# A change to a kernel

A Trainium2 kernel in raw Bass. Each change is traced through the code before it is run; then its result is given, and at the end why.

## The inputs

From the reference program:

~~~python
kernel_name = 'mk_adaln_ffn_d1_seqx_r8_919c57'
~~~

The reference program's inputs, by name, type and shape:

~~~text
x: float32 [16, 128, 128]
fside_Bx1x1024x16_0: float32 [16, 1, 128, 16]
cond_1024: float32 [16, 128]
L0_cond_W: float32 [128, 128]
L0_cond_fc_bias: float32 [128]
L0_ffn_gate_w: float32 [16, 128]
L0_ffn_up_w: float32 [16, 512, 128]
L0_ffn_up_b: float32 [16, 512]
L0_ffn_gw: float32 [16, 512, 128]
L0_ffn_gb: float32 [16, 512]
L0_ffn_down_w: float32 [16, 128, 512]
L0_ffn_down_b: float32 [16, 128]
L0_ffn_sh_gate_w: float32 [256, 128]
L0_ffn_sh_up_w: float32 [256, 128]
L0_ffn_sh_down_w: float32 [128, 256]
~~~

## The kernel

This version passes the check below.

~~~python
from contextlib import ExitStack
import concourse.bass as bass
from concourse import mybir
ALU = mybir.AluOpType
ACT = mybir.ActivationFunctionType
AX_X = mybir.AxisListType.X
F32 = mybir.dt.float32
BF16 = mybir.dt.bfloat16
I32 = mybir.dt.int32
P = 128
B = 16
T = B * P
R = 16
E = 16
CAP = T * 2 // E
CT = CAP // P
F = 512
FC = F // P
SH = 256
SC = SH // P
K = P // E
CH = T // K
HB = CH // P
ROW = P + E
UPPER = [4.0 ** (6 - n) for n in range(7)]
LOWER = [4.0 ** (7 - n) / 65536 for n in range(8)]
STEPS = len(UPPER) + len(LOWER)
C_WT, C_COND, C_FCB, C_GATE, C_ID, C_J, C_UNIT = 0, 128, 144, 145, 385, 513, 514
C_NEXT = C_UNIT + 3 * STEPS
C_N = C_NEXT + 3 * STEPS
WARM = 10
SEARCHED = 13
GATE_AT = P - E
B_ONES, B_HALF, B_LOW, B_IOTA = 0, P, 2 * P, 3 * P
B_BLK = B_IOTA + P * B
B_N = B_BLK + E * B
S_G, S_U, S_D = 0, SH, 2 * SH
S_N = 3 * SH
G_G, G_U, G_GB, G_UB = 0, F, 2 * F, 2 * F + FC
G_N = 2 * F + 2 * FC
def moe_program(nc, xT, x, fsT, cf, cb, shw, wgu, wd, down_b, out):
    ctx = ExitStack()
    with ctx:
        def sb(name, shape, dt=F32):
            return ctx.enter_context(nc.sbuf_tensor(name, shape, dt))
        def sem(name):
            return ctx.enter_context(nc.semaphore(name))
        table = nc.dram_tensor("h_and_scores", (T, ROW), F32, kind="Internal").ap()
        xT_sb = sb("xT_sb", [P, B, P])
        x_sb = sb("x_sb", [P, B, P])
        fsT_sb = sb("fsT_sb", [R, B, P])
        cf_sb = sb("cf_sb", [P, C_N])
        cb_sb = sb("cb_sb", [P, B_N], BF16)
        sh_sb = sb("sh_sb", [P, S_N])
        db_sb = sb("db_sb", [P, E, P])
        wgu_sb = [sb(f"wgu{i}", [P, G_N]) for i in range(2)]
        wd_sb = [sb(f"wd{i}", [P, FC, P]) for i in range(2)]
        biasT = sb("biasT", [P, B])
        weff = sb("weff", [P, B, P])
        hT = sb("hT", [P, T])
        hrow = sb("hrow", [P, B, ROW])
        score = sb("score", [P, CH])
        cand = sb("cand", [P, 3])
        place = sb("place", [P, 1])
        place4 = sb("place4", [P, 1])
        passed = sb("passed", [P, 3])
        fine = sb("fine", [P, CH])
        signs = sb("signs", [P, CH])
        low_half = sb("low_half", [P, CH])
        hits = sb("hits", [P, 3, CH])
        cnt = sb("cnt", [P, 3], BF16)
        warm = sb("warm", [P, 512], BF16)
        spare = sb("spare", [P, 2])
        rank_cnt = sb("rank_cnt", [P, 3], BF16)
        offs = sb("offs", [P, 2])
        above = sb("above", [P, CH])
        equal = sb("equal", [P, CH])
        zeros = sb("zeros", [P, CH])
        rank_a = sb("rank_a", [P, CH])
        rank_b = sb("rank_b", [P, CH])
        slot = sb("slot", [P, CH])
        second = sb("second", [P, E, B])
        row_of = sb("row_of", [P, E, B], BF16)
        parts = sb("parts", [P, CT, 2, E, B], BF16)
        sh_silu = sb("sh_silu", [P, SH])
        sh_up = sb("sh_up", [P, SH])
        sh_act = sb("sh_act", [P, SH])
        sh_y = sb("sh_y", [P, P])
        first = sb("first", [P, B, P])
        onehot = [sb(f"onehot{i}", [P, P, B], BF16) for i in range(2)]
        parts_of = [sb(f"parts_of{i}", [P, 2 * CT, B], BF16) for i in range(2)]
        idx_all = sb("idx_all", [P, E, CT], I32)
        idx_g = [sb(f"idx_g{i}", [P, CT], I32) for i in range(2)]
        idx_s = [sb(f"idx_s{i}", [P, CT], I32) for i in range(2)]
        rows = [sb(f"rows{i}", [P, CT, ROW]) for i in range(2)]
        weight = sb("weight", [P, E, CT])
        xinT = [sb(f"xinT{i}", [P, CAP]) for i in range(2)]
        silu = sb("silu", [P, FC, CAP])
        act_sb = [sb(f"act{i}", [P, FC, CAP]) for i in range(2)]
        y_raw = sb("y_raw", [P, CT, P])
        y_sb = [sb(f"y{i}", [P, CT, P]) for i in range(2)]
        bank = [ctx.enter_context(nc.psum_tensor(f"bank{i}", [P, 512], F32)) for i in range(8)]
        WT = cf_sb[:, C_WT:C_WT + P]
        ident = cf_sb[:, C_ID:C_ID + P]
        token = cf_sb[:, C_J:C_J + 1]
        ones = cb_sb[:, B_ONES:B_ONES + P]
        half = cb_sb[:, B_HALF:B_HALF + P]
        halves = score[:].bitcast(mybir.dt.uint16).rearrange("p (c two) -> p c two", two=2)
        lower = cb_sb[:, B_LOW:B_LOW + P]
        iota = cb_sb[:, B_IOTA:B_IOTA + P * B].rearrange("p (m b) -> p m b", b=B)
        block_at = cb_sb[:, B_BLK:B_BLK + E * B].rearrange("p (e b) -> p e b", b=B)
        ld_fs, ld_cf, ld_cb, warm_ready = sem("ld_fs"), sem("ld_cf"), sem("ld_cb"), sem("warm_ready")
        ld_x = [sem(f"ld_x{g}") for g in range(4)]
        ld_sh, ld_xrow, ld_db = sem("ld_sh"), sem("ld_xrow"), sem("ld_db")
        ld_wgu = [sem(f"ld_wgu{i}") for i in range(2)]
        ld_wd = [sem(f"ld_wd{i}") for i in range(2)]
        bias_ready, lowrank_ready, weff_ready = sem("bias_ready"), sem("lowrank_ready"), sem("weff_ready")
        y_ready, h_ready, hrow_T, hrow_ready = sem("y_ready"), sem("h_ready"), sem("hrow_T"), sem("hrow_ready")
        logits_ready, score_ready, scoreT, hscore_ready = (
            sem("logits_ready"), sem("score_ready"), sem("scoreT"), sem("hscore_ready"))
        counted, counted_act, summed, cand_ready, fine_ready, low_ready = (
            sem("counted"), sem("counted_act"), sem("summed"), sem("cand_ready"), sem("fine_ready"), sem("low_ready"))
        sh_gu, sh_silu_ready, sh_up_ready, sh_act_ready, sh_down, sh_y_ready, first_ready = (
            sem("sh_gu"), sem("sh_silu_ready"), sem("sh_up_ready"), sem("sh_act_ready"), sem("sh_down"),
            sem("sh_y_ready"), sem("first_ready"))
        rank_counted, offs_ready, slot_ready, slotT, chain = (
            sem("rank_counted"), sem("offs_ready"), sem("slot_ready"), sem("slotT"), sem("chain"))
        parts_ready, pool_turn, second_ready = sem("parts_ready"), sem("pool_turn"), sem("second_ready")
        table_done = [sem(f"table_done{i}") for i in range(2)]
        first_done = [sem(f"first_done{i}") for i in range(2)]
        onehot_ready, idx_summed, idx_ready = sem("onehot_ready"), sem("idx_summed"), sem("idx_ready")
        gathered = [sem(f"gathered{i}") for i in range(2)]
        scattered = [sem(f"scattered{i}") for i in range(2)]
        xin_T, xin_ready = sem("xin_T"), sem("xin_ready")
        gu_ready, silu_ready, act_ready = sem("gu_ready"), sem("silu_ready"), sem("act_ready")
        down_ready, y_read, y_done = sem("down_ready"), sem("y_read"), sem("y_done")
        def loads(s, e):
            return e // 2 * s + s
        UNROLL = 4
        TURNS = (E - 4) // UNROLL
        block = ctx.enter_context(nc.Block())
        @block.sync
        def _(sp):
            sp.dma_start(fsT_sb[:], fsT).then_inc(ld_fs, 16)
            sp.dma_start(cf_sb[:], cf).then_inc(ld_cf, 16)
            for g in range(4):
                sp.dma_start(xT_sb[:, 4 * g:4 * g + 4, :], xT[:, 4 * g:4 * g + 4, :]).then_inc(ld_x[g], 16)
            sp.dma_start(sh_sb[:], shw).then_inc(ld_sh, 16)
            sp.dma_start(x_sb[:], x).then_inc(ld_xrow, 16)
            for e in range(2):
                sp.dma_start(wgu_sb[e][:], wgu[e]).then_inc(ld_wgu[e], 16)
                sp.dma_start(wd_sb[e][:], wd[e]).then_inc(ld_wd[e], 16)
            sp.wait_ge(hrow_ready, 4)
            sp.wait_ge(hscore_ready, 1)
            trows = table.rearrange("(b p) c -> p b c", p=P)
            for n in range(2):
                sp.dma_start(trows[:, 8 * n:8 * n + 8, :], hrow[:, 8 * n:8 * n + 8, :]).then_inc(table_done[n], 16)
            orows = out.rearrange("b p c -> p b c")
            for n in range(2):
                sp.wait_ge(first_ready, 8 * n + 8)
                sp.dma_start(orows[:, 8 * n:8 * n + 8, :], first[:, 8 * n:8 * n + 8, :]).then_inc(first_done[n], 16)
            def load_gu(e, p):
                sp.wait_ge(act_ready, e * FC - FC)
                sp.dma_start(wgu_sb[p][:], wgu[bass.ds(e, 1)].rearrange("o p c -> (o p) c")).then_inc(ld_wgu[p], 16)
            def load_d(e, p):
                sp.wait_ge(down_ready, e - 1)
                sp.dma_start(wd_sb[p][:], wd[bass.ds(e, 1)].rearrange("o p c d -> (o p) c d")).then_inc(ld_wd[p], 16)
            with sp.Fori(0, (E - 2) // 2) as i:
                for u in range(2):
                    load_gu(i * 2 + (2 + u), u)
                    load_d(i * 2 + (2 + u), u)
            for s in scattered:
                sp.wait_ge(s, 16 * CT * E // 2)
        @block.tensor
        def _(pe):
            pe.wait_ge(warm_ready, 1)
            for _ in range(WARM):
                pe.matmul(bank[7][:, :], warm[:, 0:P], warm[:], start=True, stop=True)
            def low_rank(g):
                for n in range(4):
                    f = fsT_sb[:, 4 * g + n, :]
                    mm = pe.matmul(bank[g][:, n * P:(n + 1) * P], f, f, start=True, stop=True)
                mm.then_inc(lowrank_ready, 1)
            def project(g):
                pe.wait_ge(weff_ready, g + 1)
                pe.wait_ge(ld_x[g], 16)
                for n in range(4):
                    mm = pe.matmul(bank[4 + g][:, n * P:(n + 1) * P], weff[:, 4 * g + n, :],
                                   xT_sb[:, 4 * g + n, :], start=True, stop=True)
                mm.then_inc(y_ready, 1)
            def logits(g):
                for k in range(g * 4 // HB, (g + 1) * 4 // HB):
                    pe.wait_ge(h_ready, max(HB * (k + 1), 4))
                    at = C_GATE + GATE_AT - E * k
                    mm = pe.matmul(bank[4][:, 0:CH], cf_sb[:, at:at + P], hT[:, k * CH:(k + 1) * CH],
                                   start=(k == 0), stop=(k == K - 1))
                if g == 3:
                    mm.then_inc(logits_ready, 1)
            def h_rows(g):
                for b in range(4 * g, 4 * g + 4):
                    tr = pe.transpose(bank[g][:, b % 4 * P:(b % 4 + 1) * P], hT[:, b * P:(b + 1) * P], ident)
                tr.then_inc(hrow_T, 1)
            pe.wait_ge(ld_fs, 16)
            low_rank(0)
            low_rank(1)
            project(0)
            low_rank(2)
            project(1)
            low_rank(3)
            project(2)
            pe.wait_ge(ld_cf, 16)
            logits(0)
            project(3)
            h_rows(0)
            for g in range(1, 4):
                logits(g)
                h_rows(g)
            def shared_in(t):
                if t:
                    pe.wait_ge(sh_up_ready, t)
                for c in range(2 * SC):
                    mm = pe.matmul(bank[1][:, c * P:(c + 1) * P], sh_sb[:, c * P:(c + 1) * P],
                                   hT[:, t * P:(t + 1) * P], start=True, stop=True)
                mm.then_inc(sh_gu, 1)
            def shared_out(t):
                pe.wait_ge(sh_act_ready, t + 1)
                if t:
                    pe.wait_ge(sh_y_ready, t)
                for c in range(SC):
                    mm = pe.matmul(bank[2][:, 0:P], sh_act[:, c * P:(c + 1) * P],
                                   sh_sb[:, S_D + c * P:S_D + (c + 1) * P], start=(c == 0), stop=(c == SC - 1))
                mm.then_inc(sh_down, 1)
            def sum_counts(n):
                pe.wait_ge(counted, n + 1)
                pe.matmul(bank[0][:, 0:2], ones, cnt[:, 0:2], start=True, stop=True)
                pe.wait_ge(counted_act, n + 1)
                pe.matmul(bank[0][:, 2:3], half, cnt[:, 2:3], start=True, stop=True).then_inc(summed, 1)
            pe.wait_ge(ld_cb, 16)
            pe.wait_ge(ld_sh, 16)
            pe.wait_ge(hrow_ready, 3)
            pe.wait_ge(score_ready, 1)
            for h in range(HB):
                tr = pe.transpose(bank[5][:, h * P:(h + 1) * P], score[:, h * P:(h + 1) * P], ident)
            tr.then_inc(scoreT, 1)
            for n in range(STEPS):
                sum_counts(n)
                if n < SEARCHED:
                    shared_in(n)
                    if n:
                        shared_out(n - 1)
            shared_in(SEARCHED)
            shared_out(SEARCHED - 1)
            pe.wait_ge(rank_counted, 1)
            pe.matmul(bank[0][:, 8:10], lower, rank_cnt[:, 1:3], start=True, stop=False)
            pe.matmul(bank[0][:, 8:10], ones, rank_cnt[:, 0:2], start=False, stop=True).then_inc(offs_ready, 1)
            shared_in(SEARCHED + 1)
            shared_out(SEARCHED)
            pe.wait_ge(slot_ready, 1)
            for h in range(HB):
                tr = pe.transpose(bank[3][:, h * P:(h + 1) * P], slot[:, h * P:(h + 1) * P], ident)
            tr.then_inc(slotT, 1)
            for t in range(SEARCHED + 2, B):
                shared_in(t)
                shared_out(t - 1)
            shared_out(B - 1)
            def sum_indices(e, p, ahead):
                pe.wait_ge(onehot_ready, e + 1)
                if ahead:
                    pe.wait_ge(idx_ready, e)
                for b in range(B):
                    mm = pe.matmul(bank[0][:, 0:2 * CT], onehot[p][:, :, b], parts_of[p][:, :, b],
                                   start=(b == 0), stop=(b == B - 1))
                mm.then_inc(idx_summed, 1)
            def transpose_rows(e, p, ahead):
                pe.wait_ge(gathered[p], loads(16 * CT, e))
                if ahead:
                    pe.wait_ge(xin_ready, e)
                for c in range(CT):
                    tr = pe.transpose(bank[3][:, c * P:(c + 1) * P], rows[p][:, c, 0:P], ident)
                tr.then_inc(xin_T, 1)
            def gate_up(e, p, ahead):
                pe.wait_ge(xin_ready, e + 1)
                pe.wait_ge(ld_wgu[p], loads(16, e))
                for f in range(FC):
                    if ahead:
                        pe.wait_ge(act_ready, e * FC + (f + 1 - FC))
                    pe.matmul(bank[4 + f][:, 0:CAP], wgu_sb[p][:, G_G + f * P:G_G + (f + 1) * P], xinT[p][:],
                              start=True, stop=True)
                    pe.matmul(bank[4 + f][:, CAP:2 * CAP], wgu_sb[p][:, G_U + f * P:G_U + (f + 1) * P],
                              xinT[p][:], start=True, stop=True).then_inc(gu_ready, 1)
            def down(e, p, ahead):
                pe.wait_ge(act_ready, e * FC + FC)
                pe.wait_ge(ld_wd[p], loads(16, e))
                if ahead:
                    pe.wait_ge(y_read, e)
                for c in range(CT):
                    for f in range(FC):
                        mm = pe.matmul(bank[2][:, c * P:(c + 1) * P], act_sb[p][:, f, c * P:(c + 1) * P],
                                       wd_sb[p][:, f, :], start=(f == 0), stop=(f == FC - 1))
                mm.then_inc(down_ready, 1)
            def expert(e, p):
                transpose_rows(e + 1, 1 - p, True)
                gate_up(e, p, True)
                sum_indices(e + 3, 1 - p, True)
                down(e - 1, 1 - p, True)
            pe.wait_ge(parts_ready, 3)
            for e in range(3):
                sum_indices(e, e % 2, e > 0)
            transpose_rows(0, 0, False)
            transpose_rows(1, 1, True)
            gate_up(0, 0, False)
            sum_indices(3, 1, True)
            pe.wait_ge(sh_y_ready, B)
            with pe.Fori(0, TURNS) as i:
                for u in range(UNROLL):
                    expert(i * UNROLL + (1 + u), (1 + u) % 2)
            for e in range(E - 3, E):
                if e + 1 < E:
                    transpose_rows(e + 1, 1 - e % 2, True)
                gate_up(e, e % 2, True)
                down(e - 1, 1 - e % 2, True)
            down(E - 1, 1, True)
        @block.scalar
        def _(act):
            act.dma_start(cb_sb[:], cb).then_inc(ld_cb, 16)
            act.dma_start(db_sb[:], down_b.partition_broadcast(P)).then_inc(ld_db, 16)
            act.wait_ge(warm_ready, 1)
            act.activation(spare[:, 0:1], warm[:, 0:1], ACT.Gelu)
            act.wait_ge(bias_ready, 1)
            for b in range(B):
                if b % 4 == 0:
                    act.wait_ge(y_ready, b // 4 + 1)
                act.activation(hT[:, b * P:(b + 1) * P], bank[4 + b // 4][:, b % 4 * P:(b % 4 + 1) * P],
                               ACT.Gelu, bias=biasT[:, b:b + 1]).then_inc(h_ready, 1)
            act.wait_ge(logits_ready, 1)
            act.activation(score[:], bank[4][:, 0:CH], ACT.Sigmoid).then_inc(score_ready, 1)
            act.wait_ge(score_ready, 1)
            def second_part():
                act.wait_ge(second_ready, 1)
                act.activation(parts[:, 1, 0], second[:], ACT.Copy, scale=token).then_inc(parts_ready, 1)
            def count_third(n):
                act.wait_ge(cand_ready, n + 1)
                if n:
                    act.wait_ge(summed, n)
                if n == len(UPPER):
                    act.wait_ge(fine_ready, 1)
                with nc.allow_low_precision(reason="integers up to 256"):
                    act.activation(signs[:], halves[:, :, 1] if n < len(UPPER) else fine[:], ACT.Sign,
                                   bias=cand[:, 2:3], accum_out=cnt[:, 2:3]).then_inc(counted_act, 1)
            def shared_read(t):
                act.wait_ge(sh_gu, t + 1)
                if t:
                    act.wait_ge(sh_act_ready, t)
                act.activation(sh_silu[:], bank[1][:, 0:SH], ACT.Silu).then_inc(sh_silu_ready, 1)
                act.activation(sh_up[:], bank[1][:, SH:2 * SH], ACT.Copy).then_inc(sh_up_ready, 1)
            def shared_y(t):
                act.wait_ge(sh_down, t + 1)
                if t:
                    act.wait_ge(first_ready, t)
                act.activation(sh_y[:], bank[2][:, 0:P], ACT.Copy).then_inc(sh_y_ready, 1)
            count_third(0)
            act.activation(spare[:, 1:2], warm[:, 0:1], ACT.Silu)
            act.activation(low_half[:], halves[:, :, 0], ACT.Copy, scale=1.0 / 65536).then_inc(low_ready, 1)
            for n in range(1, STEPS):
                count_third(n)
                t = n - 1
                if t < SEARCHED:
                    shared_read(t)
                    if t:
                        shared_y(t - 1)
                if n == 1:
                    act.wait_ge(scoreT, 1)
                    act.activation(hrow[:, :, P:ROW].rearrange("p (k h) e -> p h k e", h=HB),
                                   bank[5][:, 0:CH].rearrange("p (h k e) -> p h k e", h=HB, k=K), ACT.Copy
                                   ).then_inc(hscore_ready, 1)
            for t in range(SEARCHED, B):
                shared_read(t)
                shared_y(t - 1)
                if t == SEARCHED + 1:
                    second_part()
            shared_y(B - 1)
            def read_rows(e, p, ahead):
                act.wait_ge(gathered[p], loads(16 * CT, e))
                act.activation(weight[:, bass.ds(e, 1), :].rearrange("p o c -> p (o c)"),
                               rows[p][:, :, bass.ds(P + e, 1)].rearrange("p c o -> p (c o)"), ACT.Copy)
                act.wait_ge(xin_T, e + 1)
                if ahead:
                    act.wait_ge(gu_ready, e * FC - FC)
                act.activation(xinT[p][:], bank[3][:, 0:CAP], ACT.Copy).then_inc(xin_ready, 1)
            def silus(e, p, ahead):
                for f in range(FC):
                    act.wait_ge(gu_ready, e * FC + (f + 1))
                    if ahead:
                        act.wait_ge(act_ready, e * FC + (f + 1 - FC))
                    act.activation(silu[:, f, :], bank[4 + f][:, 0:CAP], ACT.Silu,
                                   bias=wgu_sb[p][:, G_GB + f:G_GB + f + 1]).then_inc(silu_ready, 1)
            act.wait_ge(ld_wgu[0], 16)
            read_rows(0, 0, False)
            read_rows(1, 1, False)
            silus(0, 0, False)
            with act.Fori(0, TURNS) as i:
                for u in range(UNROLL):
                    e = i * UNROLL + (1 + u)
                    read_rows(e + 1, u % 2, True)
                    act.wait_ge(ld_wgu[1 - u % 2], loads(16, e))
                    silus(e, 1 - u % 2, True)
            for e in range(E - 3, E):
                if e + 1 < E:
                    read_rows(e + 1, (e + 1) % 2, True)
                act.wait_ge(ld_wgu[e % 2], loads(16, e))
                silus(e, e % 2, True)
        @block.gpsimd
        def _(pool):
            pool.wait_ge(ld_xrow, 16)
            def shared_mul(t, ahead):
                pool.wait_ge(sh_up_ready, t + 1)
                if ahead:
                    pool.wait_ge(sh_down, t)
                pool.tensor_tensor(sh_act[:], sh_silu[:], sh_up[:], ALU.mult).then_inc(sh_act_ready, 1)
            def add_x(t):
                pool.wait_ge(sh_y_ready, t + 1)
                pool.tensor_tensor(first[:, bass.ds(t, 1), :].rearrange("p o c -> p (o c)"), sh_y[:],
                                   x_sb[:, bass.ds(t, 1), :].rearrange("p o c -> p (o c)"), ALU.add
                                   ).then_inc(first_ready, 1)
            shared_mul(0, False)
            with pool.Fori(1, SEARCHED + 2) as i:
                shared_mul(i, True)
                add_x(i - 1)
            pool.wait_ge(second_ready, 1)
            pool.wait_ge(ld_cb, 16)
            pool.tensor_tensor(parts[:, 1, 1], second[:], block_at, ALU.mult).then_inc(parts_ready, 1)
            with pool.Fori(SEARCHED + 2, B) as i:
                shared_mul(i, True)
                add_x(i - 1)
            add_x(B - 1)
            def gather(e, p, ahead):
                pool.wait_ge(idx_ready, e + 1)
                if ahead:
                    pool.wait_ge(xin_ready, e - 1)
                pool.sem_inc(pool_turn, 1)
                for c in range(CT):
                    pool.indirect_dma_start(rows[p][:, c, :], None, table,
                                            bass.IndirectOffsetOnAxis(ap=idx_g[p][:, c:c + 1], axis=0)
                                            ).then_inc(gathered[p], 16)
            def scatter(e, p):
                pool.wait_ge(y_done, e + 1)
                pool.wait_ge(scattered[1 - p], (e + 1) // 2 * (16 * CT))
                pool.sem_inc(pool_turn, 1)
                for c in range(CT):
                    pool.indirect_dma_start(out.rearrange("b p c -> (b p) c"),
                                            bass.IndirectOffsetOnAxis(ap=idx_s[p][:, c:c + 1], axis=0),
                                            y_sb[p][:, c, :], None, compute_op=ALU.add
                                            ).then_inc(scattered[p], 16)
            for n in range(2):
                pool.wait_ge(table_done[n], 16)
            gather(0, 0, False)
            gather(1, 1, False)
            gather(2, 0, True)
            gather(3, 1, True)
            for n in range(2):
                pool.wait_ge(first_done[n], 16)
            with pool.Fori(0, TURNS) as i:
                for u in range(UNROLL):
                    gather(i * UNROLL + (4 + u), u % 2, True)
                    scatter(i * UNROLL + u, u % 2)
            for e in range(E - 4, E):
                scatter(e, e % 2)
        @block.vector
        def _(dve):
            linked = [0]
            def link(ins):
                linked[0] += 1
                ins.then_inc(chain, 1)
                dve.wait_ge(chain, linked[0])
            dve.memset(warm[:], 0.0).then_inc(warm_ready, 1)
            dve.memset(zeros[:], 0.0)
            dve.memset(rank_cnt[:], 0.0)
            dve.wait_ge(ld_cf, 16)
            dve.tensor_scalar(biasT[:], cf_sb[:, C_COND:C_COND + B], cf_sb[:, C_FCB:C_FCB + 1], None, ALU.add
                              ).then_inc(bias_ready, 1)
            for g in range(4):
                dve.wait_ge(lowrank_ready, g + 1)
                dve.scalar_tensor_tensor(weff[:, 4 * g:4 * g + 4, :],
                                         bank[g][:, :].rearrange("p (b o) -> p b o", b=4), 1.0 / (P * R),
                                         WT[:, None, :].broadcast_to([P, 4, P]), ALU.mult, ALU.add
                                         ).then_inc(weff_ready, 1)
            for g in range(4):
                dve.wait_ge(hrow_T, g + 1)
                dve.tensor_copy(hrow[:, 4 * g:4 * g + 4, 0:P], bank[g][:, :].rearrange("p (b o) -> p b o", b=4)
                                ).then_inc(hrow_ready, 1)
            link(dve.tensor_copy(cand[:], cf_sb[:, C_NEXT:C_NEXT + 3]))
            dve.engine_nop().then_inc(cand_ready, 1)
            dve.wait_ge(ld_cb, 16)
            dve.wait_ge(score_ready, 1)
            for n in range(STEPS):
                upper = n < len(UPPER)
                data = halves[:, :, 1] if upper else fine[:]
                first_step = n in (0, len(UPPER))
                last_step = n in (len(UPPER) - 1, STEPS - 1)
                for j in range(2):
                    c = dve.tensor_scalar(hits[:, j, :], data, cand[:, j:j + 1], -CH / 2, ALU.is_ge, ALU.add,
                                          accum_out=cnt[:, j:j + 1])
                c.then_inc(counted, 1)
                if not first_step:
                    link(dve.tensor_scalar(place4[:], place[:], 4.0, None, ALU.mult))
                dve.wait_ge(summed, n + 1)
                link(dve.tensor_scalar(passed[:], bank[0][:, 0:3], float(CAP - T // 2),
                                       0.0 if first_step else place4[:], ALU.is_ge, ALU.add,
                                       accum_out=place[:]))
                if not last_step:
                    unit = C_UNIT + 3 * n
                    nxt = C_NEXT + 3 * (n + 1)
                    dve.scalar_tensor_tensor(cand[:], cf_sb[:, unit:unit + 3], place[:],
                                             cf_sb[:, nxt:nxt + 3], ALU.mult, ALU.add).then_inc(cand_ready, 1)
                    dve.wait_ge(cand_ready, n + 2)
                elif upper:
                    dve.wait_ge(low_ready, 1)
                    dve.scalar_tensor_tensor(fine[:], halves[:, :, 1], place[:], low_half[:], ALU.subtract,
                                             ALU.add).then_inc(fine_ready, 1)
                    nxt = C_NEXT + 3 * (n + 1)
                    dve.tensor_copy(cand[:], cf_sb[:, nxt:nxt + 3]).then_inc(cand_ready, 1)
                    dve.wait_ge(cand_ready, n + 2)
            link(dve.tensor_scalar(place4[:], place[:], LOWER[-1], None, ALU.mult))
            dve.tensor_scalar(above[:], fine[:], place4[:], None, ALU.is_gt)
            link(dve.tensor_scalar(equal[:], fine[:], place4[:], None, ALU.is_equal))
            dve.tensor_tensor_scan(rank_a[:], above[:], zeros[:], 0.0, ALU.add, ALU.add)
            link(dve.tensor_tensor_scan(rank_b[:], equal[:], zeros[:], 0.0, ALU.add, ALU.add))
            dve.tensor_copy(rank_cnt[:, 1:2], rank_a[:, CH - 1:CH])
            dve.tensor_copy(rank_cnt[:, 2:3], rank_b[:, CH - 1:CH]).then_inc(rank_counted, 1)
            dve.wait_ge(offs_ready, 1)
            link(dve.tensor_copy(offs[:], bank[0][:, 8:10]))
            dve.scalar_tensor_tensor(above[:], rank_a[:], offs[:, 0:1], above[:], ALU.add, ALU.mult)
            link(dve.scalar_tensor_tensor(equal[:], rank_b[:], offs[:, 1:2], equal[:], ALU.add, ALU.mult))
            dve.tensor_tensor(slot[:], above[:], equal[:], ALU.add).then_inc(slot_ready, 1)
            dve.wait_ge(slotT, 1)
            at = bank[3][:, 0:CH].rearrange("p (b e) -> p e b", e=E)
            link(dve.tensor_scalar(second[:], at, float(P), None, ALU.is_gt))
            dve.engine_nop().then_inc(second_ready, 1)
            dve.scalar_tensor_tensor(row_of[:], second[:], -float(P), at, ALU.mult, ALU.add)
            dve.tensor_scalar(parts[:, 0, 0], at, float(P), token, ALU.is_le, ALU.mult)
            link(dve.scalar_tensor_tensor(parts[:, 0, 1], at, float(P), block_at, ALU.is_le, ALU.mult))
            dve.engine_nop().then_inc(parts_ready, 1)
            def one_hot(e, p, ahead):
                if ahead:
                    dve.wait_ge(idx_summed, e - 1)
                dve.tensor_copy(parts_of[p][:], parts[:, :, :, bass.ds(e, 1), :].rearrange("p n q o b -> p (n q o) b"))
                dve.tensor_tensor(onehot[p][:], iota, row_of[:, bass.ds(e, 1), :].broadcast_to([P, P, B]),
                                  ALU.is_equal).then_inc(onehot_ready, 1)
            def indices(e, p, ahead):
                dve.wait_ge(idx_summed, e + 1)
                if ahead:
                    dve.wait_ge(gathered[p], loads(16 * CT, e - 2))
                pair = bank[0][:, 0:2 * CT].rearrange("p (n q) -> p n q", q=2)
                with nc.allow_low_precision(reason="token numbers"):
                    dve.tensor_reduce(idx_all[:, bass.ds(e, 1), :].rearrange("p o c -> p (o c)"), pair, AX_X,
                                      ALU.add)
                    dve.tensor_reduce(idx_g[p][:], pair, AX_X, ALU.add).then_inc(idx_ready, 1)
            def gated(e, p, ahead):
                if ahead:
                    dve.wait_ge(down_ready, e - 1)
                for f in range(FC):
                    dve.wait_ge(silu_ready, e * FC + (f + 1))
                    dve.scalar_tensor_tensor(act_sb[p][:, f, :], bank[4 + f][:, CAP:2 * CAP],
                                             wgu_sb[p][:, G_UB + f:G_UB + f + 1], silu[:, f, :],
                                             ALU.add, ALU.mult).then_inc(act_ready, 1)
            def weighted(e, p):
                dve.wait_ge(down_ready, e + 1)
                dve.wait_ge(y_done, e)
                dve.tensor_tensor(y_raw[:], bank[2][:, 0:CT * P].rearrange("p (c d) -> p c d", c=CT),
                                  db_sb[:, bass.ds(e, 1), :].broadcast_to([P, CT, P]), ALU.add
                                  ).then_inc(y_read, 1)
                dve.wait_ge(scattered[p], e // 2 * (16 * CT))
                dve.tensor_copy(idx_s[p][:], idx_all[:, bass.ds(e, 1), :].rearrange("p o c -> p (o c)"))
                dve.wait_ge(y_read, e + 1)
                for c in range(CT):
                    last = dve.tensor_scalar(y_sb[p][:, c, :], y_raw[:, c, :],
                                             weight[:, bass.ds(e, 1), c], None, ALU.mult)
                last.then_inc(y_done, 1)
            dve.wait_ge(parts_ready, 3)
            one_hot(0, 0, False)
            one_hot(1, 1, False)
            indices(0, 0, False)
            one_hot(2, 0, True)
            indices(1, 1, False)
            dve.wait_ge(ld_db, 16)
            dve.wait_ge(ld_wgu[0], 16)
            one_hot(3, 1, True)
            indices(2, 0, True)
            gated(0, 0, False)
            indices(3, 1, True)
            with dve.Fori(0, TURNS) as i:
                for u in range(UNROLL):
                    e = i * UNROLL + (1 + u)
                    p = (1 + u) % 2
                    one_hot(e + 3, 1 - p, True)
                    dve.wait_ge(ld_wgu[p], loads(16, e))
                    gated(e, p, True)
                    indices(e + 3, 1 - p, True)
                    weighted(e - 1, 1 - p)
            for e in range(E - 3, E):
                dve.wait_ge(ld_wgu[e % 2], loads(16, e))
                gated(e, e % 2, True)
                weighted(e - 1, 1 - e % 2)
            weighted(E - 1, 1)
def kernel(x, fside_Bx1x1024x16_0, cond_1024, L0_cond_W, L0_cond_fc_bias, L0_ffn_gate_w, L0_ffn_up_w, L0_ffn_up_b,
           L0_ffn_gw, L0_ffn_gb, L0_ffn_down_w, L0_ffn_down_b, L0_ffn_sh_gate_w, L0_ffn_sh_up_w, L0_ffn_sh_down_w):
    import ml_dtypes
    import numpy as np
    import concourse.bacc as bacc
    from concourse.bass_utils import run_bass_kernel_spmd
    f32 = np.float32
    p = np.arange(P)
    cf = np.zeros((P, C_N), f32)
    cf[:, C_WT:C_WT + P] = np.transpose(L0_cond_W)
    cf[:, C_COND:C_COND + B] = np.transpose(cond_1024)
    cf[:, C_FCB] = L0_cond_fc_bias
    cf[:, C_GATE + GATE_AT:C_GATE + GATE_AT + E] = np.transpose(L0_ffn_gate_w)
    cf[:, C_ID:C_ID + P] = np.eye(P)
    cf[:, C_J] = p
    for n in range(STEPS):
        unit = (UPPER + LOWER)[n]
        half = 0.5 if n < len(UPPER) else 0.5 / 65536
        cf[:, C_UNIT + 3 * n:C_UNIT + 3 * n + 3] = unit, unit, -unit
        cf[:, C_NEXT + 3 * n:C_NEXT + 3 * n + 3] = unit, 2 * unit, half - 3 * unit
    cb = np.zeros((P, B_N), f32)
    same = p[:, None] % E == p[None, :] % E
    cb[:, B_ONES:B_ONES + P] = same
    cb[:, B_HALF:B_HALF + P] = 0.5 * same
    cb[:, B_LOW:B_LOW + P] = same & (p[:, None] // E < p[None, :] // E)
    cb[:, B_IOTA:B_IOTA + P * B] = np.repeat(p + 1, B)
    cb[:, B_BLK:B_BLK + E * B] = np.tile((P * np.arange(B)).reshape(K, HB).T.ravel(), E)
    cb = cb.astype(ml_dtypes.bfloat16)
    def down_layout(w):
        h = w.shape[-1]
        v = np.swapaxes(np.asarray(w), -1, -2)
        v = v.reshape(v.shape[:-2] + (h // P, P, P))
        return np.ascontiguousarray(np.moveaxis(v, -3, -2))
    def bias_layout(v):
        return np.moveaxis(np.asarray(v).reshape(E, FC, P), 1, 2)
    arrays = {
        "xT": np.ascontiguousarray(np.transpose(x, (2, 0, 1))),
        "x": np.ascontiguousarray(np.transpose(x, (1, 0, 2))),
        "fsT": np.ascontiguousarray(np.transpose(np.asarray(fside_Bx1x1024x16_0)[:, 0], (2, 0, 1))),
        "cf": cf,
        "cb": cb,
        "shw": np.concatenate([np.transpose(L0_ffn_sh_gate_w), np.transpose(L0_ffn_sh_up_w),
                               down_layout(L0_ffn_sh_down_w).reshape(P, SH)], axis=1),
        "wgu": np.concatenate([np.swapaxes(np.asarray(L0_ffn_gw), 1, 2), np.swapaxes(np.asarray(L0_ffn_up_w), 1, 2),
                               bias_layout(L0_ffn_gb), bias_layout(L0_ffn_up_b)], axis=2),
        "wd": down_layout(L0_ffn_down_w),
        "down_b": np.ascontiguousarray(L0_ffn_down_b),
    }
    nc = bacc.Bacc("TRN2", target_bir_lowering=False, num_devices=1)
    args = [nc.dram_tensor(f"in_{n}", a.shape, mybir.dt.from_np(a.dtype), kind="ExternalInput").ap()
            for n, a in arrays.items()]
    out = nc.dram_tensor("out_0", (B, P, P), F32, kind="ExternalOutput").ap()
    moe_program(nc, *args, out)
    r = run_bass_kernel_spmd(nc, [{f"in_{n}": a for n, a in arrays.items()}], core_ids=[0])
    return r.results[0]["out_0"]
~~~

## The check

Each version is built for the chip and then run in the instruction-level simulator with its race detector on. The run must end, and the outputs must be finite and agree with the reference within bounds. A version can fail by a data race, a semaphore race, a deadlock, NaN or inf, wrong values, a read of memory that it has not written, or a refusal by the build. The simulator fills memory that was never written with NaN and refuses most reads of bytes that still belong to an earlier tile. The race detector takes semaphore waits and drains, with what follows from them, as order. Queue order serves between TensorE's matmuls and transposes, except in the row-tile case below; on another engine it does not order a compute instruction's write after an earlier compute instruction's read, whatever the distance. It also counts as data races, when nothing orders them, two engines on one PSUM bank and 32-partition quadrant, reads included; two matmuls from different row tiles of one tiling mode into one bank and quadrant; and two Pool instructions in which different Q7 cores both read or both write the same 16 partitions, the cores being counted from each operand's start partition. A wait on an engine's compute instruction covers its earlier compute instructions. Most reads of SBUF or PSUM bytes last written under another tensor's name are refused, padding included.

## Change 1, to the kernel above

~~~diff
--- before.py
+++ after.py
@@ -25,11 +25,13 @@
 UPPER = [4.0 ** (6 - n) for n in range(7)]
 LOWER = [4.0 ** (7 - n) / 65536 for n in range(8)]
 STEPS = len(UPPER) + len(LOWER)
-C_WT, C_COND, C_FCB, C_GATE, C_ID, C_J, C_UNIT = 0, 128, 144, 145, 385, 513, 514
+C_WT, C_COND, C_FCB = 0, 128, 144
+C_FIRST = C_FCB + 1
+C_GATE, C_ID, C_J, C_UNIT = C_FIRST, C_FIRST + 240, C_FIRST + 368, C_FIRST + 369
 C_NEXT = C_UNIT + 3 * STEPS
 C_N = C_NEXT + 3 * STEPS
-WARM = 10
-SEARCHED = 13
+WARM = 8
+SEARCHED = 7
 GATE_AT = P - E
 B_ONES, B_HALF, B_LOW, B_IOTA = 0, P, 2 * P, 3 * P
 B_BLK = B_IOTA + P * B
@@ -69,26 +71,24 @@
         low_half = sb("low_half", [P, CH])
         hits = sb("hits", [P, 3, CH])
         cnt = sb("cnt", [P, 3], BF16)
-        warm = sb("warm", [P, 512], BF16)
+        warm = sb("warm", [P, P], BF16)
         spare = sb("spare", [P, 2])
         rank_cnt = sb("rank_cnt", [P, 3], BF16)
-        offs = sb("offs", [P, 2])
         above = sb("above", [P, CH])
         equal = sb("equal", [P, CH])
         zeros = sb("zeros", [P, CH])
-        rank_a = sb("rank_a", [P, CH])
-        rank_b = sb("rank_b", [P, CH])
+        ranks = sb("ranks", [P, 2, CH])
         slot = sb("slot", [P, CH])
         second = sb("second", [P, E, B])
         row_of = sb("row_of", [P, E, B], BF16)
-        parts = sb("parts", [P, CT, 2, E, B], BF16)
+        parts = sb("parts", [P, 2, E, B], BF16)
         sh_silu = sb("sh_silu", [P, SH])
         sh_up = sb("sh_up", [P, SH])
         sh_act = sb("sh_act", [P, SH])
         sh_y = sb("sh_y", [P, P])
         first = sb("first", [P, B, P])
         onehot = [sb(f"onehot{i}", [P, P, B], BF16) for i in range(2)]
-        parts_of = [sb(f"parts_of{i}", [P, 2 * CT, B], BF16) for i in range(2)]
+        parts_of = [sb(f"parts_of{i}", [P, CT, 4, B], BF16) for i in range(2)]
         idx_all = sb("idx_all", [P, E, CT], I32)
         idx_g = [sb(f"idx_g{i}", [P, CT], I32) for i in range(2)]
         idx_s = [sb(f"idx_s{i}", [P, CT], I32) for i in range(2)]
@@ -109,7 +109,8 @@
         lower = cb_sb[:, B_LOW:B_LOW + P]
         iota = cb_sb[:, B_IOTA:B_IOTA + P * B].rearrange("p (m b) -> p m b", b=B)
         block_at = cb_sb[:, B_BLK:B_BLK + E * B].rearrange("p (e b) -> p e b", b=B)
-        ld_fs, ld_cf, ld_cb, warm_ready = sem("ld_fs"), sem("ld_cf"), sem("ld_cb"), sem("warm_ready")
+        ld_fs, ld_wt, ld_cf, ld_cb, warm_ready = (
+            sem("ld_fs"), sem("ld_wt"), sem("ld_cf"), sem("ld_cb"), sem("warm_ready"))
         ld_x = [sem(f"ld_x{g}") for g in range(4)]
         ld_sh, ld_xrow, ld_db = sem("ld_sh"), sem("ld_xrow"), sem("ld_db")
         ld_wgu = [sem(f"ld_wgu{i}") for i in range(2)]
@@ -142,14 +143,16 @@
         @block.sync
         def _(sp):
             sp.dma_start(fsT_sb[:], fsT).then_inc(ld_fs, 16)
-            sp.dma_start(cf_sb[:], cf).then_inc(ld_cf, 16)
             for g in range(4):
                 sp.dma_start(xT_sb[:, 4 * g:4 * g + 4, :], xT[:, 4 * g:4 * g + 4, :]).then_inc(ld_x[g], 16)
+            sp.dma_start(cf_sb[:, C_FIRST:], cf[:, C_FIRST:]).then_inc(ld_cf, 16)
+            sp.dma_start(cb_sb[:], cb).then_inc(ld_cb, 16)
             sp.dma_start(sh_sb[:], shw).then_inc(ld_sh, 16)
             sp.dma_start(x_sb[:], x).then_inc(ld_xrow, 16)
             for e in range(2):
                 sp.dma_start(wgu_sb[e][:], wgu[e]).then_inc(ld_wgu[e], 16)
                 sp.dma_start(wd_sb[e][:], wd[e]).then_inc(ld_wd[e], 16)
+            sp.dma_start(db_sb[:], down_b.partition_broadcast(P)).then_inc(ld_db, 16)
             sp.wait_ge(hrow_ready, 4)
             sp.wait_ge(hscore_ready, 1)
             trows = table.rearrange("(b p) c -> p b c", p=P)
@@ -173,9 +176,12 @@
                 sp.wait_ge(s, 16 * CT * E // 2)
         @block.tensor
         def _(pe):
+            def keep_warm(n):
+                for _ in range(n):
+                    pe.matmul(bank[7][:, :], warm[:], warm[:, None, :].broadcast_to([P, 4, P]),
+                              start=True, stop=True)
             pe.wait_ge(warm_ready, 1)
-            for _ in range(WARM):
-                pe.matmul(bank[7][:, :], warm[:, 0:P], warm[:], start=True, stop=True)
+            keep_warm(WARM)
             def low_rank(g):
                 for n in range(4):
                     f = fsT_sb[:, 4 * g + n, :]
@@ -244,31 +250,31 @@
             tr.then_inc(scoreT, 1)
             for n in range(STEPS):
                 sum_counts(n)
-                if n < SEARCHED:
-                    shared_in(n)
-                    if n:
-                        shared_out(n - 1)
-            shared_in(SEARCHED)
-            shared_out(SEARCHED - 1)
+                if n < 2 * SEARCHED:
+                    (shared_out if n % 2 else shared_in)(n // 2)
+            blocks = iter(range(SEARCHED, B))
+            def shared_next():
+                t = next(blocks)
+                shared_in(t)
+                if t > SEARCHED:
+                    shared_out(t - 1)
+            shared_next()
             pe.wait_ge(rank_counted, 1)
             pe.matmul(bank[0][:, 8:10], lower, rank_cnt[:, 1:3], start=True, stop=False)
             pe.matmul(bank[0][:, 8:10], ones, rank_cnt[:, 0:2], start=False, stop=True).then_inc(offs_ready, 1)
-            shared_in(SEARCHED + 1)
-            shared_out(SEARCHED)
+            shared_next()
             pe.wait_ge(slot_ready, 1)
             for h in range(HB):
                 tr = pe.transpose(bank[3][:, h * P:(h + 1) * P], slot[:, h * P:(h + 1) * P], ident)
             tr.then_inc(slotT, 1)
-            for t in range(SEARCHED + 2, B):
-                shared_in(t)
-                shared_out(t - 1)
-            shared_out(B - 1)
+            shared_next()
             def sum_indices(e, p, ahead):
                 pe.wait_ge(onehot_ready, e + 1)
                 if ahead:
                     pe.wait_ge(idx_ready, e)
                 for b in range(B):
-                    mm = pe.matmul(bank[0][:, 0:2 * CT], onehot[p][:, :, b], parts_of[p][:, :, b],
+                    mm = pe.matmul(bank[0][:, 0:4 * CT], onehot[p][:, :, b],
+                                   parts_of[p][:, :, :, b].rearrange("p n q -> p (n q)"),
                                    start=(b == 0), stop=(b == B - 1))
                 mm.then_inc(idx_summed, 1)
             def transpose_rows(e, p, ahead):
@@ -303,13 +309,20 @@
                 gate_up(e, p, True)
                 sum_indices(e + 3, 1 - p, True)
                 down(e - 1, 1 - p, True)
-            pe.wait_ge(parts_ready, 3)
-            for e in range(3):
-                sum_indices(e, e % 2, e > 0)
+            sum_indices(0, 0, False)
+            shared_next()
+            sum_indices(1, 1, True)
+            shared_next()
+            sum_indices(2, 0, True)
+            shared_next()
+            shared_next()
             transpose_rows(0, 0, False)
+            shared_next()
+            gate_up(0, 0, False)
             transpose_rows(1, 1, True)
-            gate_up(0, 0, False)
             sum_indices(3, 1, True)
+            shared_next()
+            shared_out(B - 1)
             pe.wait_ge(sh_y_ready, B)
             with pe.Fori(0, TURNS) as i:
                 for u in range(UNROLL):
@@ -322,8 +335,7 @@
             down(E - 1, 1, True)
         @block.scalar
         def _(act):
-            act.dma_start(cb_sb[:], cb).then_inc(ld_cb, 16)
-            act.dma_start(db_sb[:], down_b.partition_broadcast(P)).then_inc(ld_db, 16)
+            act.dma_start(cf_sb[:, 0:C_FIRST], cf[:, 0:C_FIRST]).then_inc(ld_wt, 16)
             act.wait_ge(warm_ready, 1)
             act.activation(spare[:, 0:1], warm[:, 0:1], ACT.Gelu)
             act.wait_ge(bias_ready, 1)
@@ -337,7 +349,7 @@
             act.wait_ge(score_ready, 1)
             def second_part():
                 act.wait_ge(second_ready, 1)
-                act.activation(parts[:, 1, 0], second[:], ACT.Copy, scale=token).then_inc(parts_ready, 1)
+                act.activation(parts[:, 0], second[:], ACT.Copy, scale=token).then_inc(parts_ready, 1)
             def count_third(n):
                 act.wait_ge(cand_ready, n + 1)
                 if n:
@@ -363,22 +375,27 @@
             act.activation(low_half[:], halves[:, :, 0], ACT.Copy, scale=1.0 / 65536).then_inc(low_ready, 1)
             for n in range(1, STEPS):
                 count_third(n)
-                t = n - 1
-                if t < SEARCHED:
-                    shared_read(t)
-                    if t:
-                        shared_y(t - 1)
+                if n <= 2 * SEARCHED:
+                    if n % 2:
+                        shared_read(n // 2)
+                    else:
+                        shared_y(n // 2 - 1)
                 if n == 1:
                     act.wait_ge(scoreT, 1)
                     act.activation(hrow[:, :, P:ROW].rearrange("p (k h) e -> p h k e", h=HB),
                                    bank[5][:, 0:CH].rearrange("p (h k e) -> p h k e", h=HB, k=K), ACT.Copy
                                    ).then_inc(hscore_ready, 1)
-            for t in range(SEARCHED, B):
+            blocks = iter(range(SEARCHED, B))
+            def shared_next():
+                t = next(blocks)
                 shared_read(t)
-                shared_y(t - 1)
-                if t == SEARCHED + 1:
-                    second_part()
-            shared_y(B - 1)
+                if t > SEARCHED:
+                    shared_y(t - 1)
+            shared_next()
+            shared_next()
+            second_part()
+            for _ in range(5):
+                shared_next()
             def read_rows(e, p, ahead):
                 act.wait_ge(gathered[p], loads(16 * CT, e))
                 act.activation(weight[:, bass.ds(e, 1), :].rearrange("p o c -> p (o c)"),
@@ -396,8 +413,11 @@
                                    bias=wgu_sb[p][:, G_GB + f:G_GB + f + 1]).then_inc(silu_ready, 1)
             act.wait_ge(ld_wgu[0], 16)
             read_rows(0, 0, False)
+            shared_next()
+            silus(0, 0, False)
             read_rows(1, 1, False)
-            silus(0, 0, False)
+            shared_next()
+            shared_y(B - 1)
             with act.Fori(0, TURNS) as i:
                 for u in range(UNROLL):
                     e = i * UNROLL + (1 + u)
@@ -422,17 +442,16 @@
                 pool.tensor_tensor(first[:, bass.ds(t, 1), :].rearrange("p o c -> p (o c)"), sh_y[:],
                                    x_sb[:, bass.ds(t, 1), :].rearrange("p o c -> p (o c)"), ALU.add
                                    ).then_inc(first_ready, 1)
+            def shared_block(t):
+                shared_mul(t, True)
+                add_x(t - 1)
             shared_mul(0, False)
             with pool.Fori(1, SEARCHED + 2) as i:
-                shared_mul(i, True)
-                add_x(i - 1)
+                shared_block(i)
             pool.wait_ge(second_ready, 1)
             pool.wait_ge(ld_cb, 16)
-            pool.tensor_tensor(parts[:, 1, 1], second[:], block_at, ALU.mult).then_inc(parts_ready, 1)
-            with pool.Fori(SEARCHED + 2, B) as i:
-                shared_mul(i, True)
-                add_x(i - 1)
-            add_x(B - 1)
+            pool.tensor_tensor(parts[:, 1], second[:], block_at, ALU.mult).then_inc(parts_ready, 1)
+            shared_block(SEARCHED + 2)
             def gather(e, p, ahead):
                 pool.wait_ge(idx_ready, e + 1)
                 if ahead:
@@ -454,8 +473,13 @@
             for n in range(2):
                 pool.wait_ge(table_done[n], 16)
             gather(0, 0, False)
+            shared_block(SEARCHED + 3)
             gather(1, 1, False)
+            with pool.Fori(SEARCHED + 4, B - 1) as i:
+                shared_block(i)
             gather(2, 0, True)
+            shared_block(B - 1)
+            add_x(B - 1)
             gather(3, 1, True)
             for n in range(2):
                 pool.wait_ge(first_done[n], 16)
@@ -475,7 +499,7 @@
             dve.memset(warm[:], 0.0).then_inc(warm_ready, 1)
             dve.memset(zeros[:], 0.0)
             dve.memset(rank_cnt[:], 0.0)
-            dve.wait_ge(ld_cf, 16)
+            dve.wait_ge(ld_wt, 16)
             dve.tensor_scalar(biasT[:], cf_sb[:, C_COND:C_COND + B], cf_sb[:, C_FCB:C_FCB + 1], None, ALU.add
                               ).then_inc(bias_ready, 1)
             for g in range(4):
@@ -488,9 +512,14 @@
                 dve.wait_ge(hrow_T, g + 1)
                 dve.tensor_copy(hrow[:, 4 * g:4 * g + 4, 0:P], bank[g][:, :].rearrange("p (b o) -> p b o", b=4)
                                 ).then_inc(hrow_ready, 1)
+            dve.wait_ge(ld_cf, 16)
             link(dve.tensor_copy(cand[:], cf_sb[:, C_NEXT:C_NEXT + 3]))
             dve.engine_nop().then_inc(cand_ready, 1)
             dve.wait_ge(ld_cb, 16)
+            for p in range(2):
+                dve.tensor_scalar(parts_of[p][:, 0, 0, :], block_at[:, 0, :], 0.0, token, ALU.mult, ALU.add)
+                dve.tensor_copy(parts_of[p][:, 0, 1, :], block_at[:, 0, :])
+                link(dve.memset(parts_of[p][:, 1, 0:2, :], 0.0))
             dve.wait_ge(score_ready, 1)
             for n in range(STEPS):
                 upper = n < len(UPPER)
@@ -523,34 +552,31 @@
             link(dve.tensor_scalar(place4[:], place[:], LOWER[-1], None, ALU.mult))
             dve.tensor_scalar(above[:], fine[:], place4[:], None, ALU.is_gt)
             link(dve.tensor_scalar(equal[:], fine[:], place4[:], None, ALU.is_equal))
-            dve.tensor_tensor_scan(rank_a[:], above[:], zeros[:], 0.0, ALU.add, ALU.add)
-            link(dve.tensor_tensor_scan(rank_b[:], equal[:], zeros[:], 0.0, ALU.add, ALU.add))
-            dve.tensor_copy(rank_cnt[:, 1:2], rank_a[:, CH - 1:CH])
-            dve.tensor_copy(rank_cnt[:, 2:3], rank_b[:, CH - 1:CH]).then_inc(rank_counted, 1)
+            dve.tensor_tensor_scan(ranks[:, 0, :], above[:], zeros[:], 0.0, ALU.add, ALU.add)
+            link(dve.tensor_tensor_scan(ranks[:, 1, :], equal[:], zeros[:], 0.0, ALU.add, ALU.add))
+            dve.tensor_copy(rank_cnt[:, 1:3], ranks[:, :, CH - 1]).then_inc(rank_counted, 1)
             dve.wait_ge(offs_ready, 1)
-            link(dve.tensor_copy(offs[:], bank[0][:, 8:10]))
-            dve.scalar_tensor_tensor(above[:], rank_a[:], offs[:, 0:1], above[:], ALU.add, ALU.mult)
-            link(dve.scalar_tensor_tensor(equal[:], rank_b[:], offs[:, 1:2], equal[:], ALU.add, ALU.mult))
+            dve.scalar_tensor_tensor(above[:], ranks[:, 0, :], bank[0][:, 8:9], above[:], ALU.add, ALU.mult)
+            link(dve.scalar_tensor_tensor(equal[:], ranks[:, 1, :], bank[0][:, 9:10], equal[:], ALU.add, ALU.mult))
             dve.tensor_tensor(slot[:], above[:], equal[:], ALU.add).then_inc(slot_ready, 1)
             dve.wait_ge(slotT, 1)
             at = bank[3][:, 0:CH].rearrange("p (b e) -> p e b", e=E)
-            link(dve.tensor_scalar(second[:], at, float(P), None, ALU.is_gt))
-            dve.engine_nop().then_inc(second_ready, 1)
-            dve.scalar_tensor_tensor(row_of[:], second[:], -float(P), at, ALU.mult, ALU.add)
-            dve.tensor_scalar(parts[:, 0, 0], at, float(P), token, ALU.is_le, ALU.mult)
-            link(dve.scalar_tensor_tensor(parts[:, 0, 1], at, float(P), block_at, ALU.is_le, ALU.mult))
-            dve.engine_nop().then_inc(parts_ready, 1)
+            dve.tensor_scalar(second[:], at, float(P), None, ALU.is_gt).then_inc(second_ready, 1)
+            dve.wait_ge(second_ready, 1)
+            link(dve.scalar_tensor_tensor(row_of[:], second[:], -float(P), at, ALU.mult, ALU.add))
             def one_hot(e, p, ahead):
                 if ahead:
                     dve.wait_ge(idx_summed, e - 1)
-                dve.tensor_copy(parts_of[p][:], parts[:, :, :, bass.ds(e, 1), :].rearrange("p n q o b -> p (n q o) b"))
+                of = parts[:, :, bass.ds(e, 1), :].rearrange("p q o b -> p (q o) b")
+                dve.tensor_copy(parts_of[p][:, 1, 2:4, :], of)
+                dve.tensor_scalar(parts_of[p][:, 0, 2:4, :], of, -1.0, None, ALU.mult)
                 dve.tensor_tensor(onehot[p][:], iota, row_of[:, bass.ds(e, 1), :].broadcast_to([P, P, B]),
                                   ALU.is_equal).then_inc(onehot_ready, 1)
             def indices(e, p, ahead):
                 dve.wait_ge(idx_summed, e + 1)
                 if ahead:
                     dve.wait_ge(gathered[p], loads(16 * CT, e - 2))
-                pair = bank[0][:, 0:2 * CT].rearrange("p (n q) -> p n q", q=2)
+                pair = bank[0][:, 0:4 * CT].rearrange("p (n q) -> p n q", q=4)
                 with nc.allow_low_precision(reason="token numbers"):
                     dve.tensor_reduce(idx_all[:, bass.ds(e, 1), :].rearrange("p o c -> p (o c)"), pair, AX_X,
                                       ALU.add)
@@ -576,10 +602,10 @@
                     last = dve.tensor_scalar(y_sb[p][:, c, :], y_raw[:, c, :],
                                              weight[:, bass.ds(e, 1), c], None, ALU.mult)
                 last.then_inc(y_done, 1)
-            dve.wait_ge(parts_ready, 3)
+            dve.wait_ge(parts_ready, 2)
             one_hot(0, 0, False)
+            indices(0, 0, False)
             one_hot(1, 1, False)
-            indices(0, 0, False)
             one_hot(2, 0, True)
             indices(1, 1, False)
             dve.wait_ge(ld_db, 16)
~~~

### Trace

1. Hunks, in order.
- Constants: C_FIRST=145, so C_GATE=145, C_ID=385, C_J=513, C_UNIT=514, as before. WARM is 8, SEARCHED is 7.
- Buffers: `warm` [P,P]; `offs` gone; `ranks` [P,2,CH]; `parts` [P,2,E,B]; `parts_of` [P,2,4,B]. New semaphore `ld_wt`.
- Sync: the cf tail, cb and down_b loads. Scalar: the cf head.
- Tensor: broadcast warm matmul on bank 7; shared blocks (banks 1, 2) re-spaced; index sums use bank 0 columns 0:8; transpose_rows(1) follows gate_up(0).
- Scalar and Pool: shared blocks re-spaced around parts, gathers and silus.
- Vector: `ld_wt`/`ld_cf` split; `parts_of` constants; ranks; PSUM pointer scalars; `second`; one_hot; indices; order of indices(0) and one_hot(1).

2. Loads. `biasT` reads columns 128:145 and `WT` reads 0:128, all inside `cf_sb[:, 0:C_FIRST]`, and Vector waits `ld_wt`. The gate and `ident` reads on Tensor follow `pe.wait_ge(ld_cf, 16)`. `cand` and the token read on Vector follow its new `ld_cf` wait. Scalar reads token after `second_ready`, which Vector raises after that wait. `cb_sb` readers wait `ld_cb`, and `db_sb` is behind `ld_db`. The two cf transfers write disjoint columns.

3. Warm matmul. The moving operand is [128,4,128] with step 0, 512 elements; the output is one bank, 512 fp32. Partitions stay in dim 0, and warm is memset before `warm_ready`. Does a 3-D moving operand against a 2-D output build? The counts agree and the operand is an ordinary start plus step/count pattern; the builder's shape check is not printed. project(3) later writes bank 7 on the same engine.

4. Lists of shared blocks. Tensor: n=0..13 gives in(0), out(0), ..., in(6), out(6). Then nine `shared_next` calls: 3 before sum_indices(0), 1 after it, 1 after sum 1, 2 after sum 2, 1 after transpose_rows(0), 1 after sum 3, covering t=7..15; out(15) ends it. Scalar: read(0) at n=1, y(0) at n=2, ..., read(6) at n=13, y(6) at n=14; then 1+1+5+1+1=9 calls and y(15). Pool: mul 0, blocks 1..8, 9, 10, 11..14, 15, add 15. No block is missed or doubled.

5. Does the search phase block? Tensor n=1: out(0) needs `sh_act_ready` 1, from Pool after Scalar read(0), which needs `sh_gu` 1 from n=0. Scalar runs count_third(1) before read(0), so sum_counts(1) is not held. Scalar n=2: y(0) needs `sh_down` 1, issued after sum_counts(1). Tensor n=13: out(6) needs `sh_y_ready` 6, from n=12. Scalar n=14: y(6) needs `first_ready` 6, from Pool block 6. All advance.

6. Ranking phase. in(7) needs `sh_up_ready` 7, met at n=13. in(8) follows the offset matmuls; out(7) needs `sh_act_ready` 8 and `sh_y_ready` 7, and y(6) gave the 7. Scalar finishes read(8), y(7), then waits `second_ready`; Pool finishes block 8 and waits for the same. Vector's `second` needs slotT, which Tensor issues before in(9), so no cycle. out(8) needs `sh_act_ready` 9 and `sh_y_ready` 8, both already produced.

7. Index phase. Pool gather(0) needs `idx_ready` 1: Vector now runs indices(0) straight after one_hot(0), and Tensor sum_indices(0) needs only onehot 1. Pool block 10 follows, and Tensor out(10) needs `sh_act_ready` 11, which it gives. Gather(1) needs `idx_ready` 2 from sum_indices(1), which Tensor issues before in(11). Pool then serves 11..14. out(12) needs `sh_y_ready` 12: y(11) needs `first_ready` 11 from block 11. Scalar reaches read_rows(0) after read(13), y(12); transpose_rows(0) precedes in(14) on Tensor. That order matches.

8. End of prologue. Scalar read(14), y(13) pairs with Tensor in(14), out(13). Pool block 14 needs `sh_down` 14 and `sh_y_ready` 14, given there. gather(2) needs `idx_ready` 3 (Vector, before gated(0)) and `xin_ready` 1. Tensor gate_up(0), then transpose_rows(1), needs gathered[1]=32 and `xin_ready` 1; Scalar silus(0) then read_rows(1) agrees. sum_indices(3) needs onehot 4 and `idx_ready` 3, both before gated(0). in(15), out(14) need 15 muls and y(13). Pool block 15, y(15), add 15, then gather(3) with `idx_ready` 4 and `xin_ready` 2. Every count is reachable.

9. Bank 0. Vector reads `bank[0][:, 8:9]` and `9:10` directly now. Who writes bank 0 next? sum_indices(0), after `onehot_ready` 1, which Vector raises later than both reads. Bank 2: down(0) is behind `pe.wait_ge(sh_y_ready, B)`. Bank 1 rewrites wait `sh_up_ready`. Bank 3: transpose_rows(0) needs gathered[0], hence `idx_ready` 1, after `link(...row_of...)`; transpose_rows(1) waits `xin_ready` 1. Banks 4..7 in gate_up(0) follow `xin_ready` 1, past Scalar's earlier reads of them.

10. Is a PSUM pointer scalar legal? The Trainium skill's VectorE and PSUM pages say pointer scalars do not count against the one PSUM tensor input, and name a `scalar_tensor_tensor` with one. The tensor inputs there are SBUF.

11. Vector hazards. `link` on the second scan covers both scans before `ranks[:, :, CH - 1]`, shape [P,2], is copied into `rank_cnt[:, 1:3]`; counts reach 256, exact in bf16. That link also covers scan reads of `above` and `equal` before their rewrite. `second` is awaited through `second_ready` 1 before `row_of`.

12. Values. `parts_of` n=0 holds token, block, -second·token, -second·block; n=1 holds 0, 0, second·token, second·block. For row m the two matching tokens j1 (at≤128) and j2 (at>128) sum to j1+j2-j2=j1 and to j2. Unselected tokens have row 0 or, tied at the threshold but ranked past CAP, a row above 128, both absent from iota 1..128. Block values are identical for every e, multiples of 128 up to 1920, exact in bf16; sums below 4096 are exact in fp32. Reduction over q=4 matches columns n*4+q.

13. `parts_of` writers: q 0:2 of both n are set once before the search and linked; q 2:4 of both n are set in one_hot, before the instruction that raises `onehot_ready`. Rewrites for e≥2 wait `idx_summed` e-1, the reader of that buffer. All 8 columns are written. The merge "p n q -> p (n q)" has strides 64 and 16 with q=4, so it collapses. `parts_ready` has two producers and a wait of 2.

14. Gather buffers. gather(2) overwrites rows[0] after `xin_ready` 1, gather(3) rows[1] after 2. idx_g[0] is rewritten after gathered[0] reaches 32, and gather(2) cannot add before `idx_ready` 3, so the wait is not ambiguous. The same holds for gathered[1]. weight[0] is written before silus(0), so weighted(0) is ordered.

15. Space: the [P,P] warm saves 768 B, `parts` 1 KiB, and `parts_of` adds 256 B. There is one more semaphore, roughly 67 in all.

16. No fault was found. The riskiest new accesses are Vector's direct reads of bank 0, closed by `pe.wait_ge(onehot_ready, e + 1)`, and the interleaved prologue, whose counts close in steps 5 to 8. A small doubt stays on the 3-D moving operand. The forecast is a pass.

Verdict before the run: it passes the check (chance of passing: 87 in 100).

### Result

The version passed the check.

## Why change 1 passed

A near version failed with a data race:

~~~text
RaceCondition: Single-core race (core 0)
WRITE(parts_of0) without proper synchronization with prior op WRITE(parts_of0) which is DVE instruction #97, but this WRITE is only synchronized with DVE instructions through #95.
Prior Instruction I-1855 : DVE Memset out=[dt.uint32@parts_of0_set:[[64, 128], [1, 64]]] mode=Const constant=0 
Current Instruction I-1856 : DVE TensorCopy out=[dt.bfloat16@parts_of0_set+16:[[128, 128], [1, 16]]] in=[dt.bfloat16@cb_sb_set+2432:[[2688, 128], [1, 16]]] 
~~~

From that version to this one:

~~~diff
--- before.py
+++ after.py
@@ -517,4 +517,8 @@
             dve.engine_nop().then_inc(cand_ready, 1)
             dve.wait_ge(ld_cb, 16)
+            for p in range(2):
+                dve.tensor_scalar(parts_of[p][:, 0, 0, :], block_at[:, 0, :], 0.0, token, ALU.mult, ALU.add)
+                dve.tensor_copy(parts_of[p][:, 0, 1, :], block_at[:, 0, :])
+                link(dve.memset(parts_of[p][:, 1, 0:2, :], 0.0))
             dve.wait_ge(score_ready, 1)
             for n in range(STEPS):
@@ -556,9 +560,4 @@
             link(dve.scalar_tensor_tensor(equal[:], ranks[:, 1, :], bank[0][:, 9:10], equal[:], ALU.add, ALU.mult))
             dve.tensor_tensor(slot[:], above[:], equal[:], ALU.add).then_inc(slot_ready, 1)
-            for p in range(2):
-                dve.memset(parts_of[p][:], 0.0)
-                dve.tensor_copy(parts_of[p][:, 0, 1, :], block_at[:, 0, :])
-            link(dve.tensor_scalar(parts_of[0][:, 0, 0, :], block_at[:, 0, :], 0.0, token, ALU.mult, ALU.add))
-            link(dve.tensor_copy(parts_of[1][:, 0, 0, :], parts_of[0][:, 0, 0, :]))
             dve.wait_ge(slotT, 1)
             at = bank[3][:, 0:CH].rearrange("p (b e) -> p e b", e=E)
~~~

The easiest place to break was the setup of `parts_of`, written by several Vector instructions in a row with no wait between them. In the near version `dve.memset(parts_of[p][:], 0.0)` covers the whole tensor: the message shows 64 uint32 words, all 128 bf16 elements. The next instruction, `dve.tensor_copy(parts_of[p][:, 0, 1, :], block_at[:, 0, :])`, writes elements 16 to 31 of the same bytes. The message gives that pair: the memset is DVE #97, and the copy is synchronized only through #95.

Here the three setup writes are disjoint: `[:, 0, 0, :]` is elements 0 to 15, `[:, 0, 1, :]` is 16 to 31, and `link(dve.memset(parts_of[p][:, 1, 0:2, :], 0.0))` is 64 to 95. They need no order among themselves, and the link puts all three before what follows. `one_hot` later writes 32 to 63 and 96 to 127, also disjoint.

The deciding rule comes from the message: Vector queue order does not order two writes to the same bytes. The Trainium skill's VectorE page says the drain after an op does not make a same-engine read-after-write safe; it does not treat write after write. The near version's effect on a chip is not run.

The trace in hindsight. Step 13 carries the result: it assigns q 0:2 and q 2:4 to their writers and finds all 8 columns written. It says "set once before the search and linked" but never compares the three setup writes with each other, which is exactly the spot where the near version failed; step 16 names other accesses as riskiest. Recounts agree: 9 `shared_next` calls on Tensor and on Scalar, 67 semaphores, `gathered[1]` at 32. Step 3 left the builder's check of the 3-D moving operand open; the pass settles that for the build and the simulator, not for a chip. The PSUM pointer scalars of step 10 rest on the skill pages and also built.

To carry over. When a Vector setup fills one tensor with several instructions, compare the element range of each write with the others: disjoint ranges can share one wait at the end, but a whole-tensor memset followed by a partial overwrite needs a wait or an explicit drain between the two.
